# Second layer: one shared-expert tile moved from the trailing group to the seam between attention and the routed tiles, with the first routed transpose pulled forward

A Trainium2 kernel in raw Bass, reviewed for correctness before it was run.

## The reference

~~~python
import numpy as np
import jax
import jax.numpy as jnp
def _softmax(x, axis=-1):
    return jax.nn.softmax(x, axis=axis)
def _gelu(x):
    return jax.nn.gelu(x, approximate=True)
def _silu(x):
    return jax.nn.silu(x)
def _sigmoid(x):
    return jax.nn.sigmoid(x)
def _layernorm(x, axis=-1, eps=1e-05):
    m = jnp.mean(x, axis=axis, keepdims=True)
    v = jnp.var(x, axis=axis, keepdims=True)
    return (x - m) / jnp.sqrt(v + eps)
def _scatter_add(tgt, idx, src, axis=0):
    return tgt.at[idx].add(src)
def _segment_sum(src, seg, n):
    return jax.ops.segment_sum(src, seg, n)
kernel_name = 'mk_recurrent_d2_jaxref_r8_8caf19'
def setup_inputs(seed: int=0):
    np.random.seed(seed)
    _w = jnp.asarray
    def _L0_attn_setup():
        import jax, jax.numpy as jnp
        import numpy as np
        D = 128
        H = 16
        S = 256
        B = 2
        LN_EPS = 1e-05
        key = jax.random.key(seed)
        ks = jax.random.split(key, 8)
        x = jax.random.normal(ks[0], (B, S, D), dtype=jnp.float32)
        W_w = jax.random.normal(ks[1], (3 * D, D), dtype=jnp.float32) * 0.02
        W_b = jnp.zeros((3 * D,), dtype=jnp.float32)
        proj_w = jax.random.normal(ks[2], (D, D), dtype=jnp.float32) * 0.02
        proj_b = jnp.zeros((D,), dtype=jnp.float32)
        ln_g = jnp.ones((D,), dtype=jnp.float32)
        ln_b = jnp.zeros((D,), dtype=jnp.float32)
        rpb = jax.random.normal(ks[3], (2 * S - 1, H), dtype=jnp.float32)
        return {'x': x, 'W_w': W_w, 'W_b': W_b, 'proj_w': proj_w, 'proj_b': proj_b, 'ln_g': ln_g, 'ln_b': ln_b, 'rpb': rpb}
    _L0_attn_in = _L0_attn_setup()
    def _L0_ffn_setup():
        import jax, jax.numpy as jnp
        import numpy as np
        B, T, D, DFF, E = (4, 256, 128, 512, 8)
        key = jax.random.key(seed)
        ks = jax.random.split(key, 4)
        s_in = 1.0 / np.sqrt(D)
        s_ff = 1.0 / np.sqrt(DFF)
        return {'x': jax.random.normal(ks[0], (B, T, D), dtype=jnp.float32), 'gate_W': jax.random.normal(ks[1], (D, E), dtype=jnp.float32) * s_in, 'gate_b': jnp.zeros((E,), dtype=jnp.float32), 'W1': jax.random.normal(ks[2], (E, D, DFF), dtype=jnp.float32) * s_in, 'b1': jnp.zeros((E, DFF), dtype=jnp.float32), 'W2': jax.random.normal(ks[3], (E, DFF, D), dtype=jnp.float32) * s_ff, 'b2': jnp.zeros((E, D), dtype=jnp.float32)}
    _L0_ffn_in = _L0_ffn_setup()
    def _L1_attn_setup():
        import jax, jax.numpy as jnp
        import numpy as np
        GAMMA = 0.9
        SCALE_BASE = 512.0
        def _xpos(x, downscale=False):
            B, L, D = x.shape
            half = D // 2
            scale_vec = (jnp.arange(0, D, 2, dtype=jnp.float32) + 0.4 * D) / (1.4 * D)
            power = jnp.arange(L, dtype=jnp.float32) / SCALE_BASE
            scale = scale_vec[None, :] ** power[:, None]
            if downscale:
                scale = 1.0 / scale
            inv_freq = 1.0 / 10000.0 ** (jnp.arange(half, dtype=jnp.float32) / half)
            sinusoid = jnp.arange(L, dtype=jnp.float32)[:, None] * inv_freq[None, :]
            sin = jnp.repeat(jnp.sin(sinusoid) * scale, 2, axis=-1)
            cos = jnp.repeat(jnp.cos(sinusoid) * scale, 2, axis=-1)
            x_even = x[..., 0::2]
            x_odd = x[..., 1::2]
            rot = jnp.stack((-x_odd, x_even), axis=-1).reshape(x.shape)
            return x * cos + rot * sin
        def _get_D(seq_len):
            n = jnp.arange(seq_len, dtype=jnp.float32)[:, None]
            m = jnp.arange(seq_len, dtype=jnp.float32)[None, :]
            D = GAMMA ** jnp.abs(n - m)
            return D
        key = jax.random.key(seed)
        k1, k2, k3, k4 = jax.random.split(key, 4)
        B, L, H, Dh = (8, 256, 128, 128)
        X = jax.random.normal(k1, (B, L, H), dtype=jnp.float32)
        W_Q = jax.random.normal(k2, (H, Dh), dtype=jnp.float32) / H
        W_K = jax.random.normal(k3, (H, Dh), dtype=jnp.float32) / H
        W_V = jax.random.normal(k4, (H, Dh), dtype=jnp.float32) / H
        return {'X': X, 'W_Q': W_Q, 'W_K': W_K, 'W_V': W_V}
    _L1_attn_in = _L1_attn_setup()
    def _L1_ffn_setup():
        import jax, jax.numpy as jnp
        import numpy as np
        B, S, D = (2, 256, 128)
        H = 256
        E = 8
        K = 2
        HS = 256 * 1
        SCALE = 1.0 / float(np.sqrt(D))
        key = jax.random.key(seed)
        ks = jax.random.split(key, 9)
        init = 0.02
        return {'x': jax.random.normal(ks[0], (B, S, D), dtype=jnp.float32), 'Wr': jax.random.normal(ks[1], (D, E), dtype=jnp.float32) * init, 'rb': jnp.zeros((E,), dtype=jnp.float32), 'W1': jax.random.normal(ks[2], (E, D, H), dtype=jnp.float32) * init, 'W2': jax.random.normal(ks[3], (E, H, D), dtype=jnp.float32) * init, 'W3': jax.random.normal(ks[4], (E, D, H), dtype=jnp.float32) * init, 'Ws1': jax.random.normal(ks[5], (D, HS), dtype=jnp.float32) * init, 'Ws2': jax.random.normal(ks[6], (HS, D), dtype=jnp.float32) * init, 'Ws3': jax.random.normal(ks[7], (D, HS), dtype=jnp.float32) * init}
    _L1_ffn_in = _L1_ffn_setup()
    _d = {'L0_attn_x': _L0_attn_in['x'], 'L0_attn_W_w': _L0_attn_in['W_w'], 'L0_attn_W_b': _L0_attn_in['W_b'], 'L0_attn_proj_w': _L0_attn_in['proj_w'], 'L0_attn_proj_b': _L0_attn_in['proj_b'], 'L0_attn_ln_g': _L0_attn_in['ln_g'], 'L0_attn_ln_b': _L0_attn_in['ln_b'], 'L0_attn_rpb': _L0_attn_in['rpb'], 'L0_ffn_gate_W': _L0_ffn_in['gate_W'], 'L0_ffn_gate_b': _L0_ffn_in['gate_b'], 'L0_ffn_W1': _L0_ffn_in['W1'], 'L0_ffn_b1': _L0_ffn_in['b1'], 'L0_ffn_W2': _L0_ffn_in['W2'], 'L0_ffn_b2': _L0_ffn_in['b2'], 'L1_attn_W_Q': _L1_attn_in['W_Q'], 'L1_attn_W_K': _L1_attn_in['W_K'], 'L1_attn_W_V': _L1_attn_in['W_V'], 'L1_ffn_Wr': _L1_ffn_in['Wr'], 'L1_ffn_rb': _L1_ffn_in['rb'], 'L1_ffn_W1': _L1_ffn_in['W1'], 'L1_ffn_W2': _L1_ffn_in['W2'], 'L1_ffn_W3': _L1_ffn_in['W3'], 'L1_ffn_Ws1': _L1_ffn_in['Ws1'], 'L1_ffn_Ws2': _L1_ffn_in['Ws2'], 'L1_ffn_Ws3': _L1_ffn_in['Ws3']}
    _x0 = _d['L0_attn_x']
    _d['L0_attn_x'] = jax.random.normal(jax.random.fold_in(jax.random.key(seed), 1), (16, 256, 128), dtype=_x0.dtype)
    del _x0
    return _d
def reference(L0_attn_x, L0_attn_W_w, L0_attn_W_b, L0_attn_proj_w, L0_attn_proj_b, L0_attn_ln_g, L0_attn_ln_b, L0_attn_rpb, L0_ffn_gate_W, L0_ffn_gate_b, L0_ffn_W1, L0_ffn_b1, L0_ffn_W2, L0_ffn_b2, L1_attn_W_Q, L1_attn_W_K, L1_attn_W_V, L1_ffn_Wr, L1_ffn_rb, L1_ffn_W1, L1_ffn_W2, L1_ffn_W3, L1_ffn_Ws1, L1_ffn_Ws2, L1_ffn_Ws3):
    def _L0_attn_ref(x, W_w, W_b, proj_w, proj_b, ln_g, ln_b, rpb):
        import jax, jax.numpy as jnp
        import numpy as np
        D = 128
        H = 16
        S = 256
        B = 2
        LN_EPS = 1e-05
        b, s, d = x.shape
        hd = d // H
        qkv = x @ W_w.T + W_b
        q, k, v = jnp.split(qkv, 3, axis=-1)
        q, k, v = (z.reshape(b, s, H, hd).transpose(0, 2, 1, 3) for z in (q, k, v))
        attn = jnp.einsum('bhqd,bhkd->bhqk', q, k) / jnp.sqrt(jnp.float32(d))
        causal = jnp.triu(jnp.ones((s, s), dtype=bool), k=1)
        attn = jnp.where(causal[None, None], -jnp.inf, attn)
        rel_idx = jnp.arange(s)[None, :] - jnp.arange(s)[:, None] + (s - 1)
        bias = rpb[rel_idx].transpose(2, 0, 1)
        attn = attn + bias[None]
        w = jax.nn.softmax(attn, axis=-1)
        o = jnp.einsum('bhqk,bhkd->bhqd', w, v)
        o = o.transpose(0, 2, 1, 3).reshape(b, s, d)
        out = o @ proj_w.T + proj_b
        y = x + out
        mu = jnp.mean(y, axis=-1, keepdims=True)
        var = jnp.var(y, axis=-1, keepdims=True)
        return (y - mu) / jnp.sqrt(var + LN_EPS) * ln_g + ln_b
    def _L0_ffn_ref(x, gate_W, gate_b, W1, b1, W2, b2):
        import jax, jax.numpy as jnp
        import numpy as np
        B, T, D, DFF, E = (4, 256, 128, 512, 8)
        b, t, d = x.shape
        num_experts = gate_W.shape[-1]
        logits = jnp.einsum('btd,de->bte', x, gate_W) + gate_b
        top1 = jnp.argmax(logits, axis=-1).reshape(-1)
        flat_x = x.reshape(b * t, d)
        out = jnp.zeros_like(flat_x)
        for e in range(num_experts):
            mask = (top1 == e).astype(x.dtype)[:, None]
            h = jax.nn.gelu(flat_x * mask @ W1[e] + b1[e], approximate=False)
            out = out + (h @ W2[e] + b2[e]) * mask
        return out.reshape(b, t, d)
    def _L1_attn_ref(X, W_Q, W_K, W_V):
        import jax, jax.numpy as jnp
        import numpy as np
        GAMMA = 0.9
        SCALE_BASE = 512.0
        def _xpos(x, downscale=False):
            B, L, D = x.shape
            half = D // 2
            scale_vec = (jnp.arange(0, D, 2, dtype=jnp.float32) + 0.4 * D) / (1.4 * D)
            power = jnp.arange(L, dtype=jnp.float32) / SCALE_BASE
            scale = scale_vec[None, :] ** power[:, None]
            if downscale:
                scale = 1.0 / scale
            inv_freq = 1.0 / 10000.0 ** (jnp.arange(half, dtype=jnp.float32) / half)
            sinusoid = jnp.arange(L, dtype=jnp.float32)[:, None] * inv_freq[None, :]
            sin = jnp.repeat(jnp.sin(sinusoid) * scale, 2, axis=-1)
            cos = jnp.repeat(jnp.cos(sinusoid) * scale, 2, axis=-1)
            x_even = x[..., 0::2]
            x_odd = x[..., 1::2]
            rot = jnp.stack((-x_odd, x_even), axis=-1).reshape(x.shape)
            return x * cos + rot * sin
        def _get_D(seq_len):
            n = jnp.arange(seq_len, dtype=jnp.float32)[:, None]
            m = jnp.arange(seq_len, dtype=jnp.float32)[None, :]
            D = GAMMA ** jnp.abs(n - m)
            return D
        B, L, H = X.shape
        D = _get_D(L)
        Q = _xpos(X @ W_Q)
        K = _xpos(X @ W_K, downscale=True)
        V = X @ W_V
        scores = jnp.einsum('bqd,bkd->bqk', Q, K)
        p_attn = jax.nn.softmax(scores, axis=-1)
        p_attn = p_attn * D[None, :, :]
        return jnp.einsum('bqk,bkv->bqv', p_attn, V)
    def _L1_ffn_ref(x, Wr, rb, W1, W2, W3, Ws1, Ws2, Ws3):
        import jax, jax.numpy as jnp
        import numpy as np
        B, S, D = (2, 256, 128)
        H = 256
        E = 8
        K = 2
        HS = 256 * 1
        SCALE = 1.0 / float(np.sqrt(D))
        logits = jnp.einsum('bsd,de->bse', x, Wr) * SCALE
        _, idx = jax.lax.top_k(logits + rb, K)
        gathered = jnp.take_along_axis(logits, idx, axis=-1)
        w = jax.nn.softmax(gathered, axis=-1)
        w_full = jnp.sum(jax.nn.one_hot(idx, E, dtype=x.dtype) * w[..., None], axis=-2)
        h = jnp.einsum('bsd,edh->bseh', x, W1) * jax.nn.silu(jnp.einsum('bsd,edh->bseh', x, W3))
        expert_out = jnp.einsum('bseh,ehd->bsed', h, W2)
        out = jnp.einsum('bsed,bse->bsd', expert_out, w_full)
        hs = jnp.einsum('bsd,dh->bsh', x, Ws1) * jax.nn.silu(jnp.einsum('bsd,dh->bsh', x, Ws3))
        out = out + jnp.einsum('bsh,hd->bsd', hs, Ws2)
        return out
    x = L0_attn_x
    xn = _layernorm(x, axis=-1)
    s = _L0_attn_ref(xn, L0_attn_W_w, L0_attn_W_b, L0_attn_proj_w, L0_attn_proj_b, L0_attn_ln_g, L0_attn_ln_b, L0_attn_rpb)
    g = _silu(_L0_ffn_ref(xn, L0_ffn_gate_W, L0_ffn_gate_b, L0_ffn_W1, L0_ffn_b1, L0_ffn_W2, L0_ffn_b2))
    x = x + s * g
    xn = _layernorm(x, axis=-1)
    s = _L1_attn_ref(xn, L1_attn_W_Q, L1_attn_W_K, L1_attn_W_V)
    g = _silu(_L1_ffn_ref(xn, L1_ffn_Wr, L1_ffn_rb, L1_ffn_W1, L1_ffn_W2, L1_ffn_W3, L1_ffn_Ws1, L1_ffn_Ws2, L1_ffn_Ws3))
    x = x + s * g
    return x
_drawn_inputs = setup_inputs
def setup_inputs(seed=0):
    import zlib
    import numpy as np
    out = dict(_drawn_inputs(seed))
    spreads = {'L0_attn_W_b': (0.0, 0.8),
     'L0_attn_proj_b': (0.0, 0.343),
     'L0_attn_ln_g': (1.0, 0.2),
     'L0_attn_ln_b': (0.0, 0.1),
     'L0_ffn_gate_b': (0.0, 0.1),
     'L0_ffn_b1': (0.0, 0.1),
     'L0_ffn_b2': (0.0, 0.1),
     'L1_ffn_rb': (0.0, 0.8)}
    factors = {'L0_attn_W_w': 8.0,
     'L0_attn_proj_w': 6.719,
     'L0_attn_rpb': 8.0,
     'L1_attn_W_Q': 8.0,
     'L1_attn_W_K': 8.0,
     'L1_attn_W_V': 8.0,
     'L1_ffn_Wr': 8.0,
     'L1_ffn_W1': 8.0,
     'L1_ffn_W2': 8.0,
     'L1_ffn_W3': 8.0,
     'L1_ffn_Ws1': 8.0,
     'L1_ffn_Ws2': 8.0,
     'L1_ffn_Ws3': 8.0}
    for name, (base, spread) in spreads.items():
        noise = np.random.default_rng([zlib.crc32(name.encode()), seed]).standard_normal(out[name].shape)
        drawn = base * np.exp(spread * noise) if base else spread * noise
        out[name] = jnp.asarray(drawn.astype(out[name].dtype))
    for name, factor in factors.items():
        out[name] = (out[name] * factor).astype(out[name].dtype)
    return out
~~~

## The kernel before

This version passed the check below.

Parts that the change does not touch are left out, as marked.

~~~python
from contextlib import ExitStack
import numpy as np
import concourse.bass as bass
from concourse import mybir
F32 = mybir.dt.float32
BF16 = mybir.dt.bfloat16
I32 = mybir.dt.int32
ALU = mybir.AluOpType
ACT = mybir.ActivationFunctionType
X = mybir.AxisListType.X
P = 128
B, S = 16, 256
NT = B * S // P
GT = 4
NG = NT // GT
H, HD = 16, 8
E = 8
F0 = 512
F1 = 256
SLOTS = 256
SHARED = B * S // SLOTS
ROUTED0 = (B * S + E * (SLOTS - 1)) // SLOTS
ROUTED1 = (2 * B * S + E * (SLOTS - 1)) // SLOTS
AHEAD = (4, 8)
XRING = 3
SHARED0 = 6
XROW = P + 16
WCOLS1 = 6 * P
LATE = 4
LEAD = 8
TOPS = 4
LN_EPS = 1e-5
BIG = 1e30
PARTS = 3
KROWS = PARTS * PARTS * HD
QUAD = 4
EXP_FIRST = QUAD - 1
GATED = {0: (0, 1, 2), 1: (3, 4, 5), 2: (6, 7)}
RANKED = 4
WEIGHED = 3
SCATTER0 = 12
FILLED = 6
FILLS0 = -(-ROUTED0 * SLOTS // (P * FILLED))
FILLS1 = ROUTED1 * SLOTS // (P * FILLED)
HALF = H // 2
SCALE0 = float(1.0 / np.sqrt(np.float32(P)))
SCALE1 = 1.0 / float(np.sqrt(P))
class Sems:
    def __init__(self, nc, ctx):
        self.nc, self.ctx, self.all = nc, ctx, []
    def __call__(self, name):
        self.all.append(self.ctx.enter_context(self.nc.semaphore(name)))
        return self.all[-1]
# ... lines 54 to 67 left out
def middle(R, D, f, sem, before_it, m):
    loaded = len(m.y)
    y, stats, shift, best, first, pos_f = m.y, m.stats, m.shift, m.best, m.first, m.pos_f
    hit, sel, mask_bf, count1, upto, slot = m.hit, m.sel, m.mask_bf, m.count1, m.upto, m.slot
# ... lines 72 to 80 left out
    per_tile = [P, NT, E]
    own = range(SHARED0)
    p_y = p_x
    def group(g):
# ... lines 85 to 95 left out
    def tables(sp):
        sp.dma_start(f.w_sh[:], D["W"][1][E, :, :]).then_inc(s["tables_in"], 16)
        sp.dma_start(f.cos_sin, D["cos_sin"]).then_inc(s["tables_in"], 16)
        sp.dma_start(f.decay, D["decay"].rearrange("(t p) k -> p t k", p=P)).then_inc(s["tables_in"], 16)
    def turn(pe, g):
        wait_if(pe, s["xt_ok"], g - 1)
        pe.wait_ge(s["xn_ok"], GT * (g + 1))
# ... lines 103 to 136 left out
    def tensor(pe):
        for g in range(NG):
            turn(pe, g)
            if g:
                router(pe, g - 1)
        router(pe, NG - 1)
        up(pe, 0)
        for i in own:
            if i + 1 in own:
                up(pe, i + 1)
            if i == 2:
# ... lines 148 to 175 left out
    def scalar(act):
# ... lines 177 to 186 left out
        keep_logits(act)
        for i in own:
            if i + 1 in own:
                read_up(act, i + 1)
            read_y(act, i)
# ... lines 192 to 206 left out
    def gpsimd(pool):
        multiply(pool, 0)
        for g in range(NG):
            if g + 1 < NG:
                multiply(pool, g + 1)
            inverse_std(pool, g)
        for i in own:
            u = i % 2
            pool.wait_ge(s["read_ok"], 2 * (i + 1))
# ... lines 216 to 307 left out
def first_half(nc, R, D, f):
# ... lines 309 to 314 left out
    with ExitStack() as ctx:
        sem, sem_m = Sems(nc, ctx), Sems(nc, ctx)
        def sb(name, shape, dt=F32):
            return ctx.enter_context(nc.sbuf_tensor(tag + name, shape, dt))
        def ps(name):
            return ctx.enter_context(nc.psum_tensor(tag + name, [P, 512], F32))
# ... lines 321 to 396 left out
        s = {n: sem(tag + n) for n in (
# ... lines 398 to 400 left out
            "e_turned", "e_ids_ok", "e_x_ok", "e_up_ok", "e_pre_ok", "e_hid_ok", "e_down_ok", "e_y_ok", "fill_ok", "biased",
            "zeros_ok", "ones_ok", "qk_mm", "part1", "part2", "part3", "rest_ok", "v_mm", "v_ok", "scored", "max_ok",
            "low_ok", "exp_ok", "turned", "prob_ok", "weighed", "o_raw_ok", "o_turned", "rden_ok", "on_ok", "on_turned",
            "o_t_ok", "projected", "y_ok", "stats_ok", "mv_ok", "eps_ok", "rstd_ok", "yg_ok", "s_ok")}
        fill_sent = sem.pair(tag + "fill_sent")
        e_w_in = [sem(f"{tag}e_w_in{r}") for r in range(e_ahead)]
# ... lines 407 to 426 left out
        def stack(sp, b, f):
            u = b % 2
            wait_if(sp, s["scored"], H * (b - 2) + HALF * (f + 1))
            sp.wait_ge(spilled[u], 48 * (b // 2 + 1))
            heads = slice(HALF * f, HALF * (f + 1))
# ... lines 432 to 447 left out
        def e_load_x(sp, i):
# ... lines 449 to 451 left out
            if i == 0:
                sp.wait_ge(fill_sent[0], 16 * len(range(0, FILLS0 + FILLS1, 2)))
            sp.dma_start(e_x_in[r][:], D["slots0"][SLOTS * i:SLOTS * (i + 1), :].rearrange("(p t) d -> p t d", p=P)
                         ).then_inc(e_x_ready[r], 16)
        @block.sync
        def _(sp):
# ... lines 458 to 490 left out
            for u in range(2):
                sp.wait_ge(fill_sent[u], 16 * len(range(u, FILLS0 + FILLS1, 2)))
            sp.wait_ge(s["s_ok"], 2 * B)
            tables_m(sp)
            for r in range(XRING):
                sp.wait_ge(R.arrived[r], 32 * len(range(r, e_tiles, XRING)))
            sync_m(sp)
            sync_2(sp)
# ... lines 499 to 541 left out
        def score(pe, m, x):
# ... lines 543 to 548 left out
            pe.matmul(p_s[n % banks][:, 0:S], q[:, P:S], k, start=True, stop=True)
            pe.matmul(p_s[n % banks][:, S:S + P], q[:, 0:P], k[:, 0:P], start=True, stop=True).then_inc(s["scored"], 1)
        def turn(pe, m, x):
            n = QUAD * m + x
            if n == 0:
# ... lines 554 to 556 left out
            else:
                pe.wait_ge(s["low_ok"], 2 * (m + 1))
            wait_if(pe, s["prob_ok"], n - 1)
            r, bank = m % args, p_t[n % 2]
            pe.transpose(bank[:, 0:P], low[r][:, x, :], R.ident[:])
            pe.transpose(bank[:, P:S], high[r][:, x, 0:P], R.ident[:])
            pe.transpose(bank[:, S:S + P], high[r][:, x, P:S], R.ident[:]).then_inc(s["turned"], 1)
        def weigh(pe, m):
            b, g = divmod(m, quads)
            i2, i1 = divmod(g, 2)
            pe.wait_ge(s["prob_ok"], QUAD * (m + 1))
            if g == 0:
                pe.wait_ge(s["v_ok"], 2 * (b + 1))
                if b < 2:
                    pe.wait_ge(s["ones_ok"], 4)
                wait_if(pe, s["o_raw_ok"], b)
            def early(x, start, stop):
                return pe.matmul(p_o[32 * x:32 * (x + 1), S * i2:S * (i2 + 1)], va[b % 2][:, 0, i1, i2, x, :],
                                 prob[m % 2][x][:, 0:S], start=start, stop=stop)
# ... lines 576 to 578 left out
            if i1 == 0:
                for x in range(QUAD):
                    early(x, True, False)
            for x in range(QUAD):
                mm = late(x)
# ... lines 584 to 587 left out
        def turn_o(pe, b):
            pe.wait_ge(s["o_raw_ok"], b + 1)
            wait_if(pe, s["s_ok"], 2 * b)
            if b == 0:
                pe.wait_ge(s["counted"], 2)
# ... lines 593 to 617 left out
        def e_up(pe, i):
# ... lines 619 to 625 left out
            if i == 1:
                pe.wait_ge(s["prob_ok"], QUAD * last)
            for c in range(C):
                mm = pe.matmul(e_ph[u][c // 2][:, c % 2 * SLOTS:(c % 2 + 1) * SLOTS], e_w[r][:, c * P:(c + 1) * P],
# ... lines 630 to 632 left out
        def e_down(pe, i):
# ... lines 634 to 636 left out
            if i == 0:
                pe.wait_ge(s["prob_ok"], QUAD * last)
            if i == 1:
                pe.wait_ge(s["o_raw_ok"], B)
# ... lines 641 to 652 left out
        def _(pe):
# ... lines 654 to 669 left out
            for n in range(last):
                b, g = divmod(n, quads)
                for x in range(QUAD):
# ... lines 673 to 685 left out
                    if (g, x) == (3, 1) and b:
                        project_o(pe, b - 1)
                    if (g, x) == (3, 2) and b + 1 < B:
                        values(pe, b + 1)
                for part in GATED.get(n, ()):
# ... lines 691 to 715 left out
        def fill_of(n):
            b, g = divmod(n, quads)
            if n < FILLS0:
                return n
            return FILLS0 + b - 2 if g == 1 and 2 <= b < 2 + FILLS1 else None
        def normalise_x(act, g):
            for t in range(GT * g, GT * (g + 1)):
# ... lines 723 to 743 left out
        def read_v(act, b):
# ... lines 745 to 748 left out
            for k in range(2):
                whole = va[b % 2][:, k, :, :, :, :]
                own = bass.AP(tensor=whole.tensor, offset=whole.offset,
                              ap=[whole.ap[0], [2 * QUAD * 32 + 2 * HD, 2], [32, 2 * QUAD], [1, HD]])
                act.activation(own, values_in(b)[:, k * P:(k + 1) * P].rearrange("p (i m d) -> p i m d", i=2, d=HD),
                               ACT.Copy
                               ).then_inc(s["v_ok"], 1)
# ... lines 756 to 761 left out
        def numerator(act, m, x):
# ... lines 763 to 765 left out
            if x == EXP_FIRST:
                act.activation(prob[m % 2][x], p_t[n % 2][:, 0:S + P], ACT.Copy).then_inc(s["prob_ok"], 1)
            else:
                act.activation(prob[m % 2][x], p_t[n % 2][:, 0:S + P], ACT.Exp, scale=-1.0).then_inc(s["prob_ok"], 1)
        def copy_o(act, b):
            act.wait_ge(s["weighed"], quads * (b + 1))
# ... lines 772 to 778 left out
        def _(act):
# ... lines 780 to 802 left out
            for n in range(last):
                b, g = divmod(n, quads)
                for x in range(QUAD):
                    numerator(act, n, x)
                    if n + 1 < last and x == 2:
                        exponent(act, n + 1)
                    if x == 3 and n and fill_of(n - 1) is not None:
                        send_fill(act, fill_of(n - 1))
                    if (g, x) == (1, 0) and b:
                        copy_o(act, b - 1)
                    if (g, x) == (1, 1) and 0 < b < B - 2:
                        first_part(act, b + 2)
                    if (g, x) == (2, 2) and b + 2 < B:
                        second_part(act, b + 2)
                    if (g, x) == (2, 3) and b:
                        copy_ot(act, b - 1)
                    if (g, x) == (3, 3) and b + 1 < B:
                        read_v(act, b + 1)
            copy_o(act, B - 1)
# ... lines 822 to 845 left out
        def row_max(dve, m, x):
            h, r = QUAD * (m % quads) + x, m % args
            n = QUAD * m + x
            if x == 0:
                wait_if(dve, s["turned"], QUAD * (m - args + 1))
            if x == 0 and m < quads:
                dve.wait_ge(s["biased"], m + 1)
            dve.wait_ge(s["scored"], n + 1)
            for t, cols, at, out in ((1, slice(0, S), slice(0, S), high[r]), (0, slice(S, S + P), slice(P, S), low[r])):
                dve.tensor_tensor_reduce(out=out[:, x, :], in0=p_s[n % banks][:, cols], in1=bias_q[:, h, at],
# ... lines 856 to 882 left out
        def affine(dve, b, k):
            dve.wait_ge(s["yg_ok"], 2 * b + k + 1)
            dve.wait_ge(s["rstd_ok"], b + 1)
            dve.scalar_tensor_tensor(out=R.s[:, 2 * b + k, :], in0=y[:, k, :], scalar=rstd[:, k:k + 1], in1=R.ln_b[:],
                                     op0=ALU.mult, op1=ALU.add).then_inc(s["s_ok"], 1)
        def measure_x(dve, g):
            dve.wait_ge(x_in[g], 16)
# ... lines 890 to 1021 left out
        def e_result(dve, i):
# ... lines 1023 to 1025 left out
            if i == 0:
                dve.wait_ge(fill_sent[1], 16 * len(range(1, FILLS0 + FILLS1, 2)))
            got = e_py[i % 2][:, 0:2 * P].rearrange("p (k d) -> p k d", k=2)
            dve.tensor_tensor(e_y_out[r][:], got, e_b_down[i % e_ahead][:].unsqueeze(1).to_broadcast([P, 2, P]), ALU.add
                              ).then_inc(s["e_y_ok"], 1)
        @block.vector
        def _(dve):
# ... lines 1033 to 1053 left out
            for n in range(last):
                b, g = divmod(n, quads)
                for x in range(QUAD):
# ... lines 1057 to 1059 left out
                    if b >= 2:
# ... lines 1061 to 1066 left out
                        if (g, x) == (1, 0):
                            affine(dve, b - 2, 1)
                    if (g, x) in ((1, 3), (2, 1)) and 0 < b < B - 2:
                        rest(dve, b + 2, (g - 1,))
                    if (g, x) == (2, 0) and b:
                        normalise(dve, b - 1)
                    if (g, x) == (2, 3) and b + 2 < B:
                        third_part(dve, b + 2)
                    if (g, x) == (3, 2) and b:
                        residual(dve, b - 1)
                    if (g, x) == (3, 3) and b:
                        measure(dve, b - 1)
            settle(dve, B - 2)
# ... lines 1080 to 1141 left out
        def inverse_std(pool, b):
# ... lines 1143 to 1145 left out
            pool.wait_ge(s["eps_ok"], b + 1)
            wait_if(pool, s["s_ok"], 2 * b)
            pool.tensor_tensor(rstd[:], var_eps[:], R.neg_half[:].to_broadcast([P, 2]), ALU.pow
                               ).then_inc(s["rstd_ok"], 1)
        @block.gpsimd
        def _(pool):
# ... lines 1152 to 1189 left out
            for n in range(last):
                b, g = divmod(n, quads)
                if g == 0 and 0 <= b - 2 < B:
                    inverse_std(pool, b - 2)
                if n + 2 < last:
                    subtract_max(pool, n + 2)
                if g == 2 and b % 2 == 0 and b < B:
                    add_b_proj(pool, b // 2)
                if fill_of(n) is not None:
                    fill_ids(pool, fill_of(n))
                if n == SCATTER0:
                    for u in range(2):
                        pool.wait_ge(fill_sent[u], 16 * len(range(u, FILLS0, 2)))
                    pool.wait_ge(s["routed"], 1)
                at, steps = n - SCATTER0, last - 2 - SCATTER0
# ... lines 1205 to 1219 left out
def second(R, D, f, m, sem, again):
    tiles, ahead, C = ROUTED1, AHEAD[1], F1 // P
    w, x_in, y_out, x_t, hid, pre = m.w, m.x_in, m.y_out, m.x_t, m.hid1, m.pre1
    along, across, qk, v, prob, decayed, prob_t = m.along, m.across, m.qk, m.v, m.prob, m.decayed, m.prob_t
    neg_max, total, rden, top = m.neg_max, m.total1, m.rden, m.top
    bank, ms = m.bank, m.s
    pt, ph, py = bank[0], [[bank[1], bank[2]], [bank[3], bank[4]]], [bank[5], bank[6]]
    p_v, p_a, p_b, p_s, p_p, p_o = bank[0], bank[1], bank[2], bank[3:5], bank[5:7], bank[7]
    p_mix = [bank[0], bank[7]]
    s = {n: again() for n in (
        "sh_up", "sh_pre", "sh_hid", "sh_down", "sh_y",
        "turned", "x_ok", "up_ok", "pre_ok", "hid_ok", "down_ok", "y_ok",
        "renamed",
        "qk_mm", "along_ok", "across_ok", "qk_ok", "v_mm", "v_ok", "scored", "max_ok", "prob_ok",
        "decayed_ok", "p_turned", "p_turned_ok", "summed", "rden_ok", "s_ok",
        "mixed", "gate_ok", "dve_prod", "dve_x")}
    s["out_done"] = sem("h1_out_done")
    first_sent, second_sent = sem.pair("h1_first_sent"), sem.pair("h1_second_sent")
    w_in = [again() for r in range(ahead)]
    x_ready = [again() for r in range(ahead)]
    sent = [sem(f"h1_sent{r}") for r in range(ahead)]
    top_in = [again() for r in range(TOPS)]
    own, late = range(SHARED0, SHARED - LATE), range(SHARED - LATE, SHARED)
    n_own = len(own)
    def load_w(sp, i):
        r = i % ahead
        e = sp.value_load(R.tile_expert[0:1, i:i + 1], min_val=0, max_val=E - 1)
        wait_if(sp, s["down_ok"], i - ahead + 1)
        sp.dma_start(w[r], D["W"][1][e, :, :]).then_inc(w_in[r], 16)
    def load_x(sp, i):
        r = i % ahead
        wait_if(sp, sent[r], 32 * (i // ahead))
        sp.dma_start(x_in[r], D["slots1"][SLOTS * i:SLOTS * (i + 1), :].rearrange("(p t) d -> p t d", p=P)
                     ).then_inc(x_ready[r], 16)
    def load_top(sp, g):
        r = g % TOPS
        wait_if(sp, s["mixed"], g - TOPS + 1)
        for n in range(2):
            of = D["tok1"][n * B * S:(n + 1) * B * S, :].rearrange("(p t) d -> p t d", p=P)
            sp.dma_start(top[r][:, n, :, :], of[:, GT * g:GT * (g + 1), :]
                         ).then_inc(top_in[r], 16)
    def store(sp, b):
        sp.dma_start(D["out"][S * b:S * (b + 1), :].rearrange("(t p) d -> p t d", p=P),
                     R.x[:, 2 * b:2 * b + 2, :]).then_inc(s["out_done"], 16)
    def sync(sp):
        sp.wait_ge(ms["owned"], 1)
        for i in range(ahead):
            load_w(sp, i)
        for half in range(2):
# ... lines 1269 to 1273 left out
                load_w(sp, i + ahead)
            if ahead - 2 <= i + ahead - 2 < tiles:
                load_x(sp, i + ahead - 2)
        for r in range(ahead):
            sp.wait_ge(sent[r], 32 * len(range(r, tiles, ahead)))
        for g in range(NG):
            load_top(sp, g)
        for b in range(B):
            sp.wait_ge(s["dve_x"], b + 1)
            store(sp, b)
        sp.wait_ge(s["out_done"], 16 * B)
    def gpsimd(pool):
        def send_in(t, n, done):
            pool.indirect_dma_start(D["slots1"], bass.IndirectOffsetOnAxis(ap=R.pos[n][:, t:t + 1], axis=0),
                                    R.xn[:, t, :], None).then_inc(done, 16)
        def send_out(i):
            r = i % ahead
            pool.wait_ge(s["y_ok"], i + 1)
            for k in range(2):
                pool.indirect_dma_start(D["tok1"], bass.IndirectOffsetOnAxis(
                    ap=x_in[r][:, k, P:P + 1].bitcast(I32), axis=0), y_out[r][:, k, :], None
                    ).then_inc(sent[r], 16)
        halves = [range(0, NT // 2), range(NT // 2, NT)]
        def pace(n):
            if n >= 2 * n_own + LEAD and (n - 2 * n_own - LEAD) % 4 == 0:
                pool.wait_ge(s["scored"], (n - 2 * n_own - LEAD) // 4 + 1)
        pool.wait_ge(ms["xn_ok"], NT)
        pool.wait_ge(ms["weight_ok"], 1)
        pool.wait_ge(ms["placed"], 1)
        for half in range(2):
            for t in halves[half]:
                pace(t)
                send_in(t, 0, first_sent[half])
        pool.wait_ge(ms["placed"], 2)
        for half in range(2):
            pool.wait_ge(first_sent[half], 16 * (NT // 2))
            pool.iota(ids_of(R, halves[half]), [[1, NT // 2], [0, 1]], base=B * S + halves[half][0],
                      channel_multiplier=NT).then_inc(s["renamed"], 1)
            if half == 0:
                pool.wait_ge(ms["weight_ok"], 2)
            pool.tensor_copy(R.xn[:, halves[half][0]:halves[half][-1] + 1, P + 1:P + 2],
                             R.weight[1][:, halves[half][0]:halves[half][-1] + 1].unsqueeze(2)).then_inc(s["renamed"], 1)
            pool.wait_ge(s["renamed"], 2 * (half + 1))
            for t in halves[half]:
                pace(NT + t)
                send_in(t, 1, second_sent[half])
        for i in range(tiles):
            send_out(i)
    def sh_up(pe, i):
        n, u = i - own[0], i % 2
        if n < 2:
            pe.wait_ge(ms["read_ok"], 2 * (SHARED0 - 1 + n))
        wait_if(pe, s["sh_hid"], n - 1)
        if i == late[0]:
            pe.wait_ge(s["hid_ok"], tiles)
        for c in range(4):
            mm = pe.matmul(ph[u][c // 2][:, c % 2 * SLOTS:(c % 2 + 1) * SLOTS], f.w_sh[:, c * P:(c + 1) * P],
                           R.xt[:, SLOTS * i:SLOTS * (i + 1)], start=True, stop=True)
        mm.then_inc(s["sh_up"], 1)
    def sh_down(pe, i):
        n, u = i - own[0], i % 2
        if n < 2:
            pe.wait_ge(ms["y_ok"], SHARED0 - 1 + n)
        wait_if(pe, s["sh_y"], n - 1)
        if i == late[0]:
            pe.wait_ge(s["y_ok"], tiles)
        pe.wait_ge(s["sh_hid"], n + 1)
        for k in range(2):
            for c in range(C):
                mm = pe.matmul(py[u][:, k * P:(k + 1) * P], hid[u][:, c, k * P:(k + 1) * P],
                               f.w_sh[:, (4 + c) * P:(5 + c) * P], start=(c == 0), stop=(c == C - 1))
        mm.then_inc(s["sh_down"], 1)
    def turn(pe, i):
        r = i % ahead
        pe.wait_ge(x_ready[r], 16 * (i // ahead + 1))
        wait_if(pe, s["x_ok"], i)
        if i == 0:
            pe.wait_ge(s["v_ok"], B)
        for k in range(2):
            mm = pe.transpose(pt[:, k * P:(k + 1) * P], x_in[r][:, k, 0:P], R.ident[:])
        mm.then_inc(s["turned"], 1)
    def up(pe, i):
        r, u = i % ahead, i % 2
        pe.wait_ge(s["x_ok"], i + 1)
        pe.wait_ge(w_in[r], 16 * (i // ahead + 1))
        wait_if(pe, s["hid_ok"], i - 1)
        if i == 0:
            pe.wait_ge(s["across_ok"], B)
        if i == 1:
            pe.wait_ge(s["prob_ok"], 2 * B)
        for c in range(4):
            mm = pe.matmul(ph[u][c // 2][:, c % 2 * SLOTS:(c % 2 + 1) * SLOTS], w[r][:, c * P:(c + 1) * P],
                           x_t[u], start=True, stop=True)
        mm.then_inc(s["up_ok"], 1)
    def down(pe, i):
# ... lines 1369 to 1371 left out
        if i == 0:
            pe.wait_ge(s["p_turned_ok"], B)
        for k in range(2):
            for c in range(C):
# ... lines 1376 to 1378 left out
    def project(pe, b):
        wait_if(pe, s["along_ok"], b)
        wait_if(pe, s["across_ok"], b)
        if b == 0:
            pe.wait_ge(s["sh_hid"], n_own)
        for to, at in ((p_a, 0), (p_b, 2)):
            for k in range(2):
                mm = pe.matmul(to[:, k * S:(k + 1) * S], R.w_x1[:, (at + k) * P:(at + k + 1) * P],
                               R.xt[:, S * b:S * (b + 1)], start=True, stop=True)
        mm.then_inc(s["qk_mm"], 1)
    def values(pe, b):
        wait_if(pe, s["v_ok"], b)
        for k in range(2):
            at = S * b + k * P
            mm = pe.matmul(p_v[:, k * P:(k + 1) * P], R.xt[:, at:at + P], R.w_x1[:, 4 * P:5 * P],
                           start=True, stop=True)
        mm.then_inc(s["v_mm"], 1)
    def score(pe, b):
        u = b % 2
        pe.wait_ge(s["qk_ok"], b + 1)
        wait_if(pe, s["prob_ok"], 2 * (b - 1))
        for k in range(2):
            mm = pe.matmul(p_s[u][:, k * S:(k + 1) * S], qk[u][:, k * P:(k + 1) * P], qk[u][:, S:2 * S],
                           start=True, stop=True)
        mm.then_inc(s["scored"], 1)
    def turn_p(pe, b):
        u = b % 2
        pe.wait_ge(s["decayed_ok"], b + 1)
        wait_if(pe, s["p_turned_ok"], b - 1)
        if b == 0:
            pe.wait_ge(s["sh_y"], n_own)
        for k in range(2):
            for q in range(2):
                mm = pe.transpose(p_p[u][:, k * S + q * P:k * S + (q + 1) * P],
                                  decayed[:, q, k * P:(k + 1) * P], R.ident[:])
        mm.then_inc(s["p_turned"], 1)
    def weigh(pe, b):
        u = b % 2
        pe.wait_ge(s["p_turned_ok"], b + 1)
        pe.wait_ge(s["v_ok"], b + 1)
        wait_if(pe, s["s_ok"], 2 * b)
        for q in range(2):
            for k in range(2):
                mm = pe.matmul(p_o[:, q * P:(q + 1) * P], prob_t[u][:, k, q * P:(q + 1) * P], v[u][:, k, :],
                               start=(k == 0), stop=(k == 1))
        mm.then_inc(s["summed"], 1)
    def attend(pe, batches):
        lo, hi = batches[0], batches[-1]
        project(pe, lo)
        values(pe, lo)
        project(pe, lo + 1)
        score(pe, lo)
        for b in batches:
            if b + 2 <= hi:
                project(pe, b + 2)
            if b > lo:
                turn_p(pe, b - 1)
            if b < hi:
                score(pe, b + 1)
                values(pe, b + 1)
            if b > lo:
                weigh(pe, b - 1)
        turn_p(pe, hi)
        weigh(pe, hi)
    def mix(pe, g):
        r, of = g % TOPS, slice(GT * g, GT * (g + 1))
        if g == 0:
            pe.wait_ge(s["x_ok"], tiles)
            pe.wait_ge(s["s_ok"], 2 * B)
        if GT * (g + 1) > 2 * late[0]:
            pe.wait_ge(s["sh_y"], n_own + LATE)
        wait_if(pe, s["gate_ok"], g - 1)
        pe.matmul(p_mix[g % 2][:], R.ident[:], f.shared[:, of, :].rearrange("p t d -> p (t d)"), start=True, stop=False)
        pe.wait_ge(top_in[r], 32 * (g // TOPS + 1))
        for n in range(2):
            mm = pe.matmul(p_mix[g % 2][:], R.ident[:], top[r][:, n, :, :].rearrange("p t d -> p (t d)"),
                           start=False, stop=(n == 1))
        mm.then_inc(s["mixed"], 1)
    def tensor(pe):
        sh_up(pe, own[0])
        for i in own:
            if i + 1 in own:
                sh_up(pe, i + 1)
            sh_down(pe, i)
        attend(pe, range(B))
        turn(pe, 0)
        turn(pe, 1)
        up(pe, 0)
        for i in range(tiles):
            if i + 2 < tiles:
                turn(pe, i + 2)
            if i + 1 < tiles:
                up(pe, i + 1)
            down(pe, i)
        sh_up(pe, late[0])
        for i in late:
            if i + 1 in late:
                sh_up(pe, i + 1)
            sh_down(pe, i)
        for g in range(NG):
            mix(pe, g)
    def sh_gate(act, i):
        n, u = i - own[0], i % 2
        act.wait_ge(s["sh_up"], n + 1)
        wait_if(act, s["sh_hid"], n - 1)
        if i == late[0]:
            act.wait_ge(s["hid_ok"], tiles)
        act.activation(pre[u].rearrange("p c s -> p (c s)"), ph[u][1][:], ACT.Silu).then_inc(s["sh_pre"], 1)
    def x_copy(act, i):
        act.wait_ge(s["turned"], i + 1)
        wait_if(act, s["up_ok"], i - 1)
# ... lines 1490 to 1500 left out
    def exponent(act, b):
# ... lines 1502 to 1504 left out
        for k in range(2):
            act.activation(prob[:, k, :], p_s[b % 2][:, k * S:(k + 1) * S], ACT.Exp, bias=neg_max[:, k:k + 1],
                           accum_out=total[:, k:k + 1]).then_inc(s["prob_ok"], 1)
    def read_turned(act, b):
        u = b % 2
        act.wait_ge(s["p_turned"], b + 1)
        wait_if(act, s["summed"], b - 1)
        act.activation(prob_t[u].rearrange("p t k -> p (t k)"), p_p[u][:], ACT.Copy
                       ).then_inc(s["p_turned_ok"], 1)
    def out(act, b):
        act.wait_ge(s["summed"], b + 1)
        act.wait_ge(s["rden_ok"], b + 1)
        for k in range(2):
            act.activation(R.s[:, 2 * b + k, :], p_o[:, k * P:(k + 1) * P], ACT.Copy,
                           scale=rden[b % 2][:, k:k + 1]).then_inc(s["s_ok"], 1)
    def gate_group(act, g):
        of = slice(GT * g, GT * (g + 1))
        act.wait_ge(s["mixed"], g + 1)
        act.activation(f.shared[:, of, :].rearrange("p t d -> p (t d)"), p_mix[g % 2][:], ACT.Silu
                       ).then_inc(s["gate_ok"], 1)
    def read_scores(act, batches):
        lo, hi = batches[0], batches[-1]
        read_v(act, lo)
        for b in batches:
            exponent(act, b)
            if b > lo:
                read_turned(act, b - 1)
            if b < hi:
                read_v(act, b + 1)
            if b > lo:
                out(act, b - 1)
        read_turned(act, hi)
        out(act, hi)
    def scalar(act):
        for i in own:
            sh_gate(act, i)
        read_scores(act, range(B))
        x_copy(act, 0)
        x_copy(act, 1)
        gate_it(act, 0)
        for i in range(tiles):
            if i + 2 < tiles:
                x_copy(act, i + 2)
            if i + 1 < tiles:
                gate_it(act, i + 1)
        for i in late:
            sh_gate(act, i)
        for g in range(NG):
            gate_group(act, g)
    def sh_mult(dve, i):
        n, u = i - own[0], i % 2
        dve.wait_ge(s["sh_pre"], n + 1)
        wait_if(dve, s["sh_down"], n - 1)
        if i == late[0]:
            dve.wait_ge(s["down_ok"], tiles)
        dve.tensor_tensor(hid[u].rearrange("p c s -> p (c s)"), ph[u][0][:],
                          pre[u].rearrange("p c s -> p (c s)"), ALU.mult).then_inc(s["sh_hid"], 1)
    def sh_read(dve, i):
        n, u = i - own[0], i % 2
        dve.wait_ge(s["sh_down"], n + 1)
        dve.tensor_copy(f.shared[:, 2 * i:2 * i + 2, :], py[u][:, 0:2 * P].rearrange("p (k d) -> p k d", k=2)
                        ).then_inc(s["sh_y"], 1)
    def mult(dve, i):
        u = i % 2
        dve.wait_ge(s["pre_ok"], i + 1)
        wait_if(dve, s["down_ok"], i - 1)
        if i < 2:
            dve.wait_ge(s["sh_down"], n_own)
        dve.tensor_tensor(hid[u].rearrange("p c s -> p (c s)"), ph[u][0][:],
                          pre[u].rearrange("p c s -> p (c s)"), ALU.mult).then_inc(s["hid_ok"], 1)
# ... lines 1575 to 1582 left out
    def rotate(dve, b):
        dve.wait_ge(s["qk_mm"], b + 1)
        wait_if(dve, s["qk_ok"], b)
        dve.tensor_tensor(along, p_a[:], f.cos_sin[:, 0, :], ALU.mult).then_inc(s["along_ok"], 1)
        dve.tensor_tensor(across, p_b[:], f.cos_sin[:, 1, :], ALU.mult).then_inc(s["across_ok"], 1)
    def add_across(dve, b):
        dve.wait_ge(s["across_ok"], b + 1)
        wait_if(dve, s["scored"], b - 1)
        dve.tensor_tensor(qk[b % 2], along, across, ALU.add).then_inc(s["qk_ok"], 1)
    def row_max(dve, b):
        dve.wait_ge(s["scored"], b + 1)
        wait_if(dve, s["prob_ok"], 2 * b)
        dve.tensor_reduce(neg_max[:], p_s[b % 2][:].rearrange("p (t k) -> p t k", t=2), X, ALU.max,
                          negate=True).then_inc(s["max_ok"], 1)
    def decay_it(dve, b):
        dve.wait_ge(s["prob_ok"], 2 * (b + 1))
        wait_if(dve, s["p_turned"], b)
        dve.tensor_tensor(decayed, prob, f.decay, ALU.mult).then_inc(s["decayed_ok"], 1)
    def invert_total(dve, b):
        dve.wait_ge(s["prob_ok"], 2 * (b + 1))
        wait_if(dve, s["s_ok"], 2 * (b - 1))
        dve.reciprocal(rden[b % 2][:], total[:]).then_inc(s["rden_ok"], 1)
    def finish(dve, g):
        pair = range(2 * g, 2 * g + 2)
        dve.wait_ge(s["gate_ok"], g + 1)
        for b in pair:
            of = slice(2 * b, 2 * b + 2)
            dve.wait_ge(s["s_ok"], 2 * (b + 1))
            dve.tensor_tensor(R.s[:, of, :], R.s[:, of, :], f.shared[:, of, :], ALU.mult).then_inc(s["dve_prod"], 1)
        for b in pair:
            of = slice(2 * b, 2 * b + 2)
            dve.wait_ge(s["dve_prod"], b + 1)
            dve.tensor_tensor(R.x[:, of, :], R.x[:, of, :], R.s[:, of, :], ALU.add).then_inc(s["dve_x"], 1)
    def rotations(dve):
        for b in range(2):
            rotate(dve, b)
            add_across(dve, b)
        row_max(dve, 0)
        for b in range(B):
            if b + 2 < B:
                rotate(dve, b + 2)
            decay_it(dve, b)
            invert_total(dve, b)
            if b + 2 < B:
                add_across(dve, b + 2)
            if b + 1 < B:
                row_max(dve, b + 1)
    def vector(dve):
        sh_mult(dve, own[0])
        for i in own:
            if i + 1 in own:
                sh_mult(dve, i + 1)
            sh_read(dve, i)
        rotations(dve)
        mult(dve, 0)
        for i in range(tiles):
            if i + 1 < tiles:
                mult(dve, i + 1)
            read_y(dve, i)
        sh_mult(dve, late[0])
        for i in late:
            if i + 1 in late:
                sh_mult(dve, i + 1)
            sh_read(dve, i)
        for g in range(NG):
            finish(dve, g)
    return sync, tensor, scalar, gpsimd, vector
class Second:
    def __init__(self, nc, ctx):
        def sb(name, shape):
            return ctx.enter_context(nc.sbuf_tensor("f_" + name, shape, F32))
        self.shared = sb("shared", [P, NT, P])
        self.shared_as_bias = self.shared[:].rearrange("p t d -> p (t d)").rearrange("p (h s) -> p h s", h=H)
        self.w_sh = sb("w_sh", [P, WCOLS1])
        self.w_sh_as_prob = [self.w_sh[:, (S + P) * x:(S + P) * (x + 1)] for x in range(2)]
        self.cos_sin_as_high, self.decay_as_low = sb("cos_sin", [P, QUAD, S]), sb("decay", [P, QUAD, P])
        self.cos_sin = self.cos_sin_as_high[:].rearrange("p h s -> p (h s)").rearrange("p (n c) -> p n c", n=2)
        self.decay = self.decay_as_low[:].rearrange("p h s -> p (h s)").rearrange("p (t k) -> p t k", t=2)
class Middle:
    pass
class Resident:
    def __init__(self, nc, ctx):
        def sem(name):
            return ctx.enter_context(nc.semaphore("k_" + name))
# ... lines 1667 to 1669 left out
        def sb(name, shape, dt=F32):
            return ctx.enter_context(nc.sbuf_tensor("k_" + name, shape, dt))
# ... lines 1672 to 1690 left out
def build(nc, D):
    D["slots0"] = nc.dram_tensor("slots0", [FILLS0 * P * FILLED, XROW], F32, kind="Internal").ap()
    D["slots1"] = nc.dram_tensor("slots1", [ROUTED1 * SLOTS, XROW], F32, kind="Internal").ap()
    D["tok0"] = nc.dram_tensor("tok0", [B * S + FILLS0 * P * FILLED, P], F32, kind="Internal").ap()
    D["tok1"] = nc.dram_tensor("tok1", [(2 * B + ROUTED1) * S, P], F32, kind="Internal").ap()
    D["parts"] = nc.dram_tensor("parts", [2 * (3 * PARTS - 1) * P, S], BF16, kind="Internal").ap()
    with ExitStack() as ctx:
        R = Resident(nc, ctx)
# ... lines 1699 to 1712 left out
def kernel(**inputs):
# ... lines 1714 to 1749 left out
    D = {k: nc.dram_tensor("in_" + k, v.shape, mybir.dt.from_np(v.dtype), kind="ExternalInput").ap()
         for k, v in arrays.items()}
    D["out"] = nc.dram_tensor("out_0", (B * S, P), F32, kind="ExternalOutput").ap()
# ... lines 1753 to 1757 left out
~~~

## The change

The change fills the idle tail of the second layer's attention. One of the four trailing shared-expert tiles (`LATE` goes from 4 to 3) becomes `between`, whose up, gate, multiply, down and read are issued around the last batch's `turn_p` and `weigh`. The transpose and copy of the first routed tile are pulled into the same gap. The tiles before attention are now `early`, and new waits on `along_ok`, `across_ok`, `s_ok`, `prob_ok` and `p_turned_ok` protect the PSUM banks and buffers shared with attention.

~~~diff
--- before.py
+++ after.py
@@ -25,9 +25,9 @@
 XRING = 3
 SHARED0 = 6
 XROW = P + 16
 WCOLS1 = 6 * P
-LATE = 4
+LATE = 3
 LEAD = 8
 TOPS = 4
 LN_EPS = 1e-5
 BIG = 1e30
@@ -1240,8 +1240,10 @@
     sent = [sem(f"h1_sent{r}") for r in range(ahead)]
     top_in = [again() for r in range(TOPS)]
     own, late = range(SHARED0, SHARED - LATE), range(SHARED - LATE, SHARED)
     n_own = len(own)
+    early, between = own[:-1], own[-1]
+    n_early = len(early)
     def load_w(sp, i):
         r = i % ahead
         e = sp.value_load(R.tile_expert[0:1, i:i + 1], min_val=0, max_val=E - 1)
         wait_if(sp, s["down_ok"], i - ahead + 1)
@@ -1294,10 +1296,10 @@
                     ap=x_in[r][:, k, P:P + 1].bitcast(I32), axis=0), y_out[r][:, k, :], None
                     ).then_inc(sent[r], 16)
         halves = [range(0, NT // 2), range(NT // 2, NT)]
         def pace(n):
-            if n >= 2 * n_own + LEAD and (n - 2 * n_own - LEAD) % 4 == 0:
-                pool.wait_ge(s["scored"], (n - 2 * n_own - LEAD) // 4 + 1)
+            if n >= 2 * n_early + LEAD and (n - 2 * n_early - LEAD) % 4 == 0:
+                pool.wait_ge(s["scored"], (n - 2 * n_early - LEAD) // 4 + 1)
         pool.wait_ge(ms["xn_ok"], NT)
         pool.wait_ge(ms["weight_ok"], 1)
         pool.wait_ge(ms["placed"], 1)
         for half in range(2):
@@ -1323,8 +1325,14 @@
         n, u = i - own[0], i % 2
         if n < 2:
             pe.wait_ge(ms["read_ok"], 2 * (SHARED0 - 1 + n))
         wait_if(pe, s["sh_hid"], n - 1)
+        if i == between:
+            pe.wait_ge(s["along_ok"], B)
+            pe.wait_ge(s["across_ok"], B)
+            pe.wait_ge(s["s_ok"], 2 * (B - 2))
+            if i % 2:
+                pe.wait_ge(s["prob_ok"], 2 * B)
         if i == late[0]:
             pe.wait_ge(s["hid_ok"], tiles)
         for c in range(4):
             mm = pe.matmul(ph[u][c // 2][:, c % 2 * SLOTS:(c % 2 + 1) * SLOTS], f.w_sh[:, c * P:(c + 1) * P],
@@ -1334,8 +1342,10 @@
         n, u = i - own[0], i % 2
         if n < 2:
             pe.wait_ge(ms["y_ok"], SHARED0 - 1 + n)
         wait_if(pe, s["sh_y"], n - 1)
+        if i == between:
+            pe.wait_ge(s["p_turned_ok"], B)
         if i == late[0]:
             pe.wait_ge(s["y_ok"], tiles)
         pe.wait_ge(s["sh_hid"], n + 1)
         for k in range(2):
@@ -1405,9 +1415,9 @@
         u = b % 2
         pe.wait_ge(s["decayed_ok"], b + 1)
         wait_if(pe, s["p_turned_ok"], b - 1)
         if b == 0:
-            pe.wait_ge(s["sh_y"], n_own)
+            pe.wait_ge(s["sh_y"], n_early)
         for k in range(2):
             for q in range(2):
                 mm = pe.transpose(p_p[u][:, k * S + q * P:k * S + (q + 1) * P],
                                   decayed[:, q, k * P:(k + 1) * P], R.ident[:])
@@ -1437,10 +1447,13 @@
                 score(pe, b + 1)
                 values(pe, b + 1)
             if b > lo:
                 weigh(pe, b - 1)
+        sh_up(pe, between)
         turn_p(pe, hi)
+        turn(pe, 0)
         weigh(pe, hi)
+        sh_down(pe, between)
     def mix(pe, g):
         r, of = g % TOPS, slice(GT * g, GT * (g + 1))
         if g == 0:
             pe.wait_ge(s["x_ok"], tiles)
@@ -1455,14 +1468,13 @@
                            start=False, stop=(n == 1))
         mm.then_inc(s["mixed"], 1)
     def tensor(pe):
         sh_up(pe, own[0])
-        for i in own:
-            if i + 1 in own:
+        for i in early:
+            if i + 1 in early:
                 sh_up(pe, i + 1)
             sh_down(pe, i)
         attend(pe, range(B))
-        turn(pe, 0)
         turn(pe, 1)
         up(pe, 0)
         for i in range(tiles):
             if i + 2 < tiles:
@@ -1532,15 +1544,16 @@
             if b < hi:
                 read_v(act, b + 1)
             if b > lo:
                 out(act, b - 1)
+        sh_gate(act, between)
         read_turned(act, hi)
+        x_copy(act, 0)
         out(act, hi)
     def scalar(act):
-        for i in own:
+        for i in early:
             sh_gate(act, i)
         read_scores(act, range(B))
-        x_copy(act, 0)
         x_copy(act, 1)
         gate_it(act, 0)
         for i in range(tiles):
             if i + 2 < tiles:
@@ -1627,14 +1640,16 @@
                 add_across(dve, b + 2)
             if b + 1 < B:
                 row_max(dve, b + 1)
     def vector(dve):
-        sh_mult(dve, own[0])
-        for i in own:
-            if i + 1 in own:
+        sh_mult(dve, early[0])
+        for i in early:
+            if i + 1 in early:
                 sh_mult(dve, i + 1)
             sh_read(dve, i)
         rotations(dve)
+        sh_mult(dve, between)
+        sh_read(dve, between)
         mult(dve, 0)
         for i in range(tiles):
             if i + 1 < tiles:
                 mult(dve, i + 1)
~~~

## The check

The check is the build for the chip, then a run in the instruction-level simulator with its race detector on. The run must end, and the outputs must be finite and agree with the reference within bounds. The ways it can end:

A. it passes
B. a data race: two accesses to the same memory (SBUF, PSUM or DRAM) that nothing orders, a PSUM bank conflict among them
C. a semaphore race: a wait that different increments can meet, or an increment or clear that is not ordered with a wait and can change what the wait sees
D. deadlock or hang: instructions wait on each other for ever, whether the build finds the cycle, the simulator stops, or the run times out
E. NaN or inf turns up in an output or on the way
F. wrong values: finite, but they differ from the reference by more than the check allows
G. a read of memory that was never written or still holds another tile's data, or an access out of bounds
H. the build refuses the kernel: no space, an operand or instruction that the hardware rules do not allow, or a check of the builder such as low-precision accumulation
I. the chip stops the program with an error

## The review, before the run

Numbers first. `SHARED` = 4096/256 = 16, `SHARED0` = 6, `LATE` = 3. So `own` = 6..12 with `n_own` = 7, `early` = 6..11 with `n_early` = 6, `between` = 12, and `late` = 13..15. Before the change, `own` was 6..11 and `n_own` was 6. Every use of `n_own` that meant "the tiles before attention" must therefore become `n_early`.

**Uses of `n_own`, one by one**
- `pace`: changed to `n_early`, so the same thresholds as before. The largest wait is at n = 60, `scored` >= 11 of 16. Safe.
- `turn_p`, b == 0: `sh_y` >= `n_early` = 6, which the early `sh_read` calls supply. Safe.
- `mult`, i < 2: `sh_down` >= 7. DVE has already passed `sh_read(dve, between)`, which needs the same count. Safe.
- `mix`: `sh_y` >= `n_own + LATE` = 10, as before. The guard `GT * (g + 1) > 2 * late[0]` starts at g = 6, before anything from tile 13 is read. Safe.
- `project`, b == 0: `pe.wait_ge(s["sh_hid"], n_own)`. The diff does not touch this line, so it now asks for 7. This is the place that deserves the least trust.

**Tracing `sh_hid`**
Only `sh_mult` on DVE increments it, once per shared tile. In `vector`, the early loop gives six increments, for tiles 6 to 11. Then comes `rotations(dve)`, and only after it `sh_mult(dve, between)`, the seventh.

`rotations` starts with `rotate(dve, 0)`, which does `dve.wait_ge(s["qk_mm"], b + 1)`. `qk_mm` is incremented only at the end of `project`. On PE, `attend` starts with `project(pe, lo)`, b = 0, and that waits for `sh_hid` >= 7. PE waits for DVE's seventh multiply, and DVE waits for PE's first projection.

The seventh multiply also needs `sh_pre` >= 7 from `sh_gate(act, between)`, which needs `sh_up(pe, between)`. PE issues that after the attention loop, so the cycle closes a second way.

The other engines stop behind it. ACT finishes six gates and blocks in `read_v(act, 0)`, because `values(pe, 0)` follows the blocked projection. Pool reaches `pace(20)` and waits for `scored` >= 1. SP cannot complete the routed loads and stores that depend on Pool and PE. No engine can supply the missing increment. The Trainium skill's page on debugging hangs lists an unsatisfiable set of semaphore waits as a first cause of a hang.

**What runs before the stall**
The early tiles on PE, ACT and DVE have the same order, banks and waits as the six `own` tiles had. No new race or bad read is visible before the stop.

**The rest of the change, past the stall**
- `sh_up(between)`: tile 12 is even, so `ph[0]` is banks 1 and 2, shared with `p_a` and `p_b`. `along_ok` and `across_ok` >= 16 cover their readers.
- `s_ok` >= 28 is met by `out(act, 13)`, before ACT reaches `sh_gate(act, between)`. No cycle there.
- `sh_down(between)`: `py[0]` is bank 5, shared with `p_p[0]`. `p_turned_ok` >= 16 covers it.
- The early `turn(pe, 0)` uses bank 0, shared with `p_v`, and `v_ok` >= 16 covers it. `x_copy(act, 0)` keeps a matching place on ACT.
- `up(pe, 0)` reuses banks 1 and 2 after PE has waited `sh_hid` >= 7 in `sh_down`. That comes after both readers.
- `down(pe, 0)` reuses bank 5 after `sh_read(between)`. As far as is shown, only DVE order through `mult(0)` and `hid_ok` protects it. It is never reached.
- The aliases of `hid`, `pre` and `x_t` are not shown, so the `s_ok` guard cannot be fully checked.

Shapes, dtypes and numerics are those of the old trailing tile.

Chances: A 2, B 2, C 1, D 93, E 0, F 1, G 1, H 0, I 0.

Forecast: D.

## The result

The version deadlocked.

~~~text
DeadlockException: Deadlock detected!
simulate(): machine quiescent with 39 timeline(s) still parked — deadlock:
  core 0 I-1060: parked on SemWait { wait: SyncWait { sync_type: semaphore, id: 238, ant_name: Some("h1_second_sent0"), wait_mode: sem_ge_imm, wait_value: Some(256), wait_reg: None }, receive_overhead_ns: 0 }
  core 0 I-10734: parked on SemWait { wait: SyncWait { sync_type: semaphore, id: 126, ant_name: Some("a0_gated"), wait_mode: sem_ge_imm, wait_value: Some(1), wait_reg: None }, receive_overhead_ns: 7 }
  core 0 I-10735: parked on DeviceAcquire { device: Engine { engine: DVE, component: WAIT_STAGE }, role: OTHER, parts: DeviceParts { mask: 65535, mode: 0 } }
  core 0 I-10737: parked on DeviceAcquire { device: Engine { engine: DVE, component: WAIT_STAGE }, role: OTHER, parts: DeviceParts { mask: 65535, mode: 0 } }
  core 0 I-10739: parked on DeviceAcquire { device: Engine { engine: DVE, component: WAIT_STAGE }, role: OTHER, parts: DeviceParts { mask: 65535, mode: 0 } }
  core 0 I-12198: parked on SemWait { wait: SyncWait { sync_type: semaphore, id: 132, ant_name: Some("a0_route"), wait_mode: sem_ge_imm, wait_value: Some(1), wait_reg: None }, receive_overhead_ns: 8 }
  core 0 I-12791: parked on DeviceAcquire { device: Engine { engine: Activation, component: WAIT_STAGE }, role: OTHER, parts: DeviceParts { mask: 65535, mode: 0 } }
  core 0 I-5487: parked on DeviceAcquire { device: Engine { engine: PE, component: WAIT_STAGE }, role: OTHER, parts: DeviceParts { mask: 65535, mode: 0 } }
  core 0 I-5487: parked on SemWait { wait: SyncWait { sync_type: semaphore, id: 115, ant_name: Some("a0_w_x1_in"), wait_mode: sem_ge_imm, wait_value: Some(7), wait_reg: None }, receive_overhead_ns: 29 }
  core 0 I-5488: parked on DeviceAcquire { device: Engine { engine: PE, component: WAIT_STAGE }, role: OTHER, parts: DeviceParts { mask: 65535, mode: 0 } }
  core 0 I-5489: parked on DeviceAcquire { device: Engine { engine: PE, component: WAIT_STAGE }, role: OTHER, parts: DeviceParts { mask: 65535, mode: 0 } }
  core 0 I-5490: parked on DeviceAcquire { device: Engine { engine: PE, component: WAIT_STAGE }, role: OTHER, parts: DeviceParts { mask: 65535, mode: 0 } }
  core 0 I-5491: parked on DeviceAcquire { device: Engine { engine: PE, component: WAIT_STAGE }, role: OTHER, parts: DeviceParts { mask: 65535, mode: 0 } }
  core 0 I-5492: parked on DeviceAcquire { device: Engine { engine: PE, component: WAIT_STAGE }, role: OTHER, parts: DeviceParts { mask: 65535, mode: 0 } }
[cut]
~~~

## The repair

A later version passed the same check. Against the failing version:

~~~diff
--- before.py
+++ after.py
@@ -1384,19 +1384,19 @@
         for k in range(2):
             for c in range(C):
                 mm = pe.matmul(py[u][:, k * P:(k + 1) * P], hid[u][:, c, k * P:(k + 1) * P],
                                w[r][:, (4 + c) * P:(5 + c) * P], start=(c == 0), stop=(c == C - 1))
         mm.then_inc(s["down_ok"], 1)
     def project(pe, b):
         wait_if(pe, s["along_ok"], b)
         wait_if(pe, s["across_ok"], b)
         if b == 0:
-            pe.wait_ge(s["sh_hid"], n_own)
+            pe.wait_ge(s["sh_hid"], n_early)
         for to, at in ((p_a, 0), (p_b, 2)):
             for k in range(2):
                 mm = pe.matmul(to[:, k * S:(k + 1) * S], R.w_x1[:, (at + k) * P:(at + k + 1) * P],
                                R.xt[:, S * b:S * (b + 1)], start=True, stop=True)
         mm.then_inc(s["qk_mm"], 1)
     def values(pe, b):
         wait_if(pe, s["v_ok"], b)
         for k in range(2):
             at = S * b + k * P
~~~

## Why

**The fault.** The fault is one line that the change left as it was, in `project`: `if b == 0: pe.wait_ge(s["sh_hid"], n_own)`. `LATE = 3` changes what `n_own` counts. `own` is now 6..12, so `n_own` goes from 6 to 7, while only the six tiles of `early` are finished before attention. The wait meant that the up products of the shared tiles before attention have been read out of PSUM. The change moved that meaning to `n_early`, and this line still asks for seven.

**Code order, waiter and holder.**
- PE, in `tensor`: the `early` loop, then `attend`, whose first call is `project(pe, lo)` with `b == 0`. It waits for `sh_hid` >= 7 there. `sh_up(pe, between)` comes only after the batch loop of `attend`.
- DVE, in `vector`: `sh_mult(dve, early[0])` and the `early` loop give `sh_hid` its six increments. Then comes `rotations(dve)`, whose first call `rotate(dve, 0)` waits for `qk_mm` >= 1. `sh_mult(dve, between)`, the seventh increment, comes after `rotations`.

`qk_mm` is raised only at the end of `project`. PE therefore waits for DVE's seventh multiply, and DVE waits for PE's first projection. The seventh multiply also needs `sh_pre` >= 7, hence `sh_up(pe, between)`, which stands behind the blocked wait on PE.

**The message.** I-5487, which is also parked on the PE wait stage, waits for value 7 on id 115. I-10734 waits for value 1 on id 126, and the instructions printed right after it are parked on DVE's wait stage. The names `a0_w_x1_in` and `a0_gated` look odd because `s` is filled by `again()`, which appears to hand out semaphores of an earlier phase.

If `again()` gives consecutive ids in list order, the numbers fit. `sh_hid` is at index 2 and `qk_mm` at index 13, a distance of 11, and 126 − 115 = 11. On the same count id 132 is `scored`, at index 19. I-12198 waiting there for 1 fits Pool in `pace(20)`, since 2·6 + 8 = 20. The wait on `h1_second_sent0` for 256 = 16·16 needs sends that Pool issues after that point.

**The repair.** Its only changed line is the wait in `project`, from `n_own` to `n_early`. Six is reached by DVE before `rotations`, so `project(pe, 0)` can run and the cycle is gone. The repaired version passed the same check with the race detector on.

It is a cure, because the wait still does its job. `sh_hid` >= 6 means that every early multiply has read `ph[u][0]`, and each multiply follows its gate's read of `ph[u][1]` through `sh_pre`. Banks 1 to 4 are then free for `p_a`, `p_b` and `p_s`. Tile 12 has not been put there yet. When it is, `sh_up` waits on `along_ok` and `across_ok` under `if i == between`.

No other line changed. So the added waits for `between`, the forward-moved `turn(pe, 0)` and `x_copy(act, 0)`, and the `n_own` left in `mult` and `mix` had no part in the deadlock.

**Not settled.** The body of `again()` and the cut part of the message are not printed. The mapping of ids to names is therefore inferred, though the values 7 and 1 and the one-line repair support it.

## On a chip

It would hang on a chip too: PE and DVE each run their own instruction stream in the code's order, and neither increment can come. This rests on the code and on the skill's hang-debugging page, which lists an unsatisfiable set of semaphore waits among the causes of a hang. It was not run on a chip.

## The review in hindsight

The review was right, in letter and in line. The deciding step was to list every use of `n_own` after its value had changed and to ask at each one whether seven increments are available there. At `project` it then set DVE's order (`early` loop, `rotations`, `sh_mult(dve, between)`) against PE's and found the cycle. The printed wait for 7 and the repair of that line agree.

One small flaw: "ACT finishes six gates and blocks in `read_v(act, 0)`" is stated as fact, although the body of that function is left out. The printed message does not show which semaphore ACT waits on. The argument does not depend on it. The order noted at `down(pe, 0)` drew no objection from the race detector in the repaired run.

## What to carry to other kernels

When a change gives a counted group an item that is finished only after a later phase has begun, the group's size no longer equals the number finished before that phase. List every wait that uses the size, unchanged lines included, and ask for each what the engine that gives the last increment must wait for before it. If that engine itself waits first for something the waiter issues later, the program stops. Here one threshold of 7 where 6 was available stopped the machine.
